# A change to a kernel

A Trainium2 kernel in raw Bass. Each change is traced through the code before it is run; then its result is given, and at the end why.

## The inputs

From the reference program:

~~~python
kernel_name = 'mk_metaformer_d2_conv_nchw512_r4_7f288f'
~~~

The reference program's inputs, by name, type and shape:

~~~text
x: float32 [8, 128, 16, 16]
L0_conv_w_qkv: float32 [384, 128, 1, 1]
L0_conv_w_dw: float32 [384, 1, 5, 5]
L0_conv_w_pw: float32 [384, 8, 1, 1]
L0_conv_w_proj: float32 [128, 256, 1, 1]
L0_conv_bn_gamma: float32 [128]
L0_conv_bn_beta: float32 [128]
L0_conv_bn_mean: float32 [128]
L0_conv_bn_var: float32 [128]
L0_ffn_gate_w: float32 [8, 128]
L0_ffn_w1: float32 [8, 128, 512]
L0_ffn_b1: float32 [8, 512]
L0_ffn_w2: float32 [8, 512, 128]
L0_ffn_b2: float32 [8, 128]
L1_conv_wq: float32 [128, 128]
L1_conv_bq: float32 [128]
L1_conv_wk: float32 [128, 128]
L1_conv_bk: float32 [128]
L1_conv_wv: float32 [128, 128]
L1_conv_bv: float32 [128]
L1_conv_wo: float32 [128, 128]
L1_conv_bo: float32 [128]
L1_ffn_router_w: float32 [16, 128]
L1_ffn_gate_w: float32 [16, 128, 256]
L1_ffn_up_w: float32 [16, 128, 256]
L1_ffn_down_w: float32 [16, 256, 128]
~~~

## The kernel

This version passes the check below. Parts that the changes do not touch are left out, as marked.

~~~python
from contextlib import ExitStack
import concourse.bass as bass
from concourse import mybir
F32 = mybir.dt.float32
F16 = mybir.dt.float16
I32 = mybir.dt.int32
ALU = mybir.AluOpType
ACT = mybir.ActivationFunctionType
AX = mybir.AxisListType
C = 128
B, HW = 8, 16
S = HW * HW
T = B * S
CH = 512
NCH = T // CH
TT = T // 128
# ... lines 17 to 27 left out
CWR = 3
# ... lines 29 to 32 left out
E0, F0 = 8, 512
E1, F1 = 16, 256
# ... lines 35 to 40 left out
UPS, HBUF, BEHIND = 4, 4, 4
EXPERT, BLOCK = 0, 1
NB = 2 * T // 128
# ... lines 44 to 48 left out
ATT_SCALE = float(C) ** -0.5
V_BANKS = (6, 7, 2, 3)
P_BANKS = (3, 6)
# ... lines 52 to 54 left out
def metaformer(nc, x, x_tok, qkv_w, taps_in, late_w, w1, w2, b2, up1, down1, out):
# ... lines 56 to 58 left out
    with ctx:
        def sb(name, shape, dt=F32, own=ctx):
            return own.enter_context(nc.sbuf_tensor(name, shape, dt))
        def sem(name):
            return ctx.enter_context(nc.semaphore(name))
        bank = [ctx.enter_context(nc.psum_tensor(f"bank{i}", [128, CH], F32)) for i in range(8)]
        ident = sb("ident", [128, 128])
        center = sb("center", [128, 128])
        mean_w = sb("mean_w", [128, 1])
        ones = sb("ones", [128, 128])
        before = sb("before", [128, 128], F16)
# ... lines 70 to 74 left out
        tok_w = sb("tok_w", [128, 2, C + E1])
# ... lines 76 to 80 left out
        eps = sb("eps", [128, 3])
        act_scratch = sb("act_scratch", [128, 1])
        (W_Q, W_K, W_V, W_P0, W_P1, W_AQ, W_AK, W_AV, W_AO, W_SM) = range(10)
        wT = sb("wT", [128, 10, 128])
        wq_raw = sb("wq_raw", [128, 3, 128])
        SM = {n: i for i, n in enumerate(
            ["gamma", "beta", "mean", "var", "bq", "bk", "bv", "bo"])}
        ROUT0, ROUT1 = 8, 8 + E0
# ... lines 89 to 94 stand in the diff
        wide = sb("wide", [128, 2 * T])
        xn, xc = wide[:, 0:T], wide[:, T:2 * T]
        y_acc = wide
        ln_sq = sb("ln_sq", [128, T])
        ln_r = sb("ln_r", [128, 2, TT])
        ln_diag = sb("ln_diag", [128, 2, 4, 128])
        tok_ss = sb("tok_ss", [128, TT])
        tok_std = sb("tok_std", [128, TT])
        x_stat = sb("x_stat", [128, TT, 6])
        x_mv = sb("x_mv", [128, TT, 2])
# ... lines 105 to 119 left out
        pair_w = sb("pair_w", [128, 2, TT])
        dest = [sb(f"dest{r}", [128, NB], I32) for r in range(2)]
        token = [sb(f"token{r}", [128, NB], I32) for r in range(2)]
        items = [sb(f"items{r}", [1, 2, NI1 + 1], I32) for r in range(2)]
        place_of = sb("place_of", [128, NB], I32)
# ... lines 125 to 138 left out
        mid_ctx = ExitStack()
        sq_q = sb("sq_q", [128, T], F32, mid_ctx)
        sq_k = sb("sq_k", [128, T], F32, mid_ctx)
        sq_vT = sb("sq_vT", [128, TT, 128], F32, mid_ctx)
        sq_p = sb("sq_p", [128, 3, 2, S], F32, mid_ctx)
# ... lines 144 to 150 stand in the diff
        b2_all = sb("b2_all", [128, E0 * C], F32, moe_ctx)
        hot_ctx = ExitStack()
        place_hot = sb("place_hot", [128, 128, 2 * TT], F16, hot_ctx)
        block_val = sb("block_val", [128, NB, 2 * TT], F16, hot_ctx)
        block_hot = sb("block_hot", [128, NB, 2 * TT], F16, hot_ctx)
# ... lines 156 to 171 left out
        x_spread, x_norm = sem("x_spread"), sem("x_norm")
        wq_mm, wq_ready = sem("wq_mm"), sem("wq_ready")
# ... lines 174 to 182 stand in the diff
        map_in = [sem(f"map_in{u}") for u in range(len(UNITS))]
        cw_built = [sem("cw_built_pool"), sem("cw_built_dve")]
# ... lines 185 to 187 left out
        nd_mm, den_step, att_div = sem("nd_mm"), sem("den_step"), sem("att_div")
        att_turned, att_out = sem("att_turned"), sem("att_out")
# ... lines 190 to 195 stand in the diff
        rt_weights, rt_totals, rt_tiles_in = sem("rt_weights"), sem("rt_totals"), sem("rt_tiles_in")
        acc_zero = sem("acc_zero")
        rt_inverse, rt_table = sem("rt_inverse"), sem("rt_table")
        rows_mm, rows_copied = sem("rows_mm"), sem("rows_copied")
# ... lines 200 to 202 left out
        y_weighed, y_added, y_turned, x_moe = sem("y_weighed"), sem("y_added"), sem("y_turned"), sem("x_moe")
# ... lines 204 to 215 left out
                m.y = sem(f"m{n}_y")
        moe = [Moe(0), Moe(1)]
# ... lines 218 to 225 stand in the diff
            return 6 + i % 2 if i < B else (6, 7, 3)[(i - B) % 3]
        def conv_send(queue, u, i, part=0, parts=1):
# ... lines 228 to 232 left out
        def build_weights(engine, u, i):
# ... lines 234 to 239 left out
            engine.tensor_tensor(
# ... lines 241 to 244 left out
                ALU.mult).then_inc(cw_built[i % 2], 1)
# ... lines 246 to 250 left out
        def engine_values(which, table, most):
            return nc.values_load_multi_w_load_instructions(
# ... lines 253 to 261 stand in the diff
            return bank[ROW_BANKS[r][i // 3]][:, (i % 3) * n:(i % 3 + 1) * n]
        ROW_GROUPS = [range(3 * g, min(3 * g + 3, TT)) for g in range(6)]
        def chunk(t, c, n=CH):
            return t[:, c * n:(c + 1) * n]
        def y_load(queue, r, k):
            queue.wait_ge(moe[r].scattered, 16 * NB)
# ... lines 268 to 272 left out
        def _(sp):
            def x_load(c):
                sp.dma_start(chunk(xs, c), chunk(x, c)).then_inc(x_in[c], 16)
            def xt_load(c):
                sp.dma_start(chunk(xc, c), chunk(x_tok, c)).then_inc(xt_in[c], 16)
# ... lines 278 to 333 left out
        def _(pool):
# ... lines 335 to 371 left out
            pool.wait_ge(tables, E1 + 10)
            pool.affine_select(out=end_cols[:, :, :], in_=end_cols[:, :, :], compare_op=ALU.is_gt, fill=0.0,
                               base=TT, pattern=[[-128, 2], [TT, E1]], channel_multiplier=-1).then_inc(tables, 1)
            for u in range(len(UNITS)):
# ... lines 376 to 381 left out
                if u == CWR + 1:
                    table(passed[:, :, :], [[128, NI1], [-128, E1 - 1]], 0, 0)
                    pool.wait_ge(tables, E1 + 14)
                    pool.affine_select(out=passed[:, :, :], in_=passed[:, :, :], compare_op=ALU.is_ge, fill=1e6,
                                       base=NB - 1, pattern=[[-1, NI1], [1, E1 - 1]], channel_multiplier=0)\
# ... lines 387 to 396 stand in the diff
                    pool.indirect_dma_start(
# ... lines 398 to 404 stand in the diff
                        out=y_dram[r], in_=y_acc[:, s * C:(s + 1) * C], in_offset=None,
                        out_offset=bass.IndirectOffsetOnAxis(ap=dest[r][:, s:s + 1], axis=0))\
                        .then_inc(m.scattered, 16)
            moe_pool(0, E0)
            moe_pool(1, E1)
        @block.scalar
        def _(act):
# ... lines 412 to 426 stand in the diff
            act.activation(wT[:, W_Q:W_V + 1, :], bank[7][:, 0:3 * 128].rearrange("p (j q) -> p j q", j=3), ACT.Copy)\
                .then_inc(wq_ready, 1)
# ... lines 429 to 433 left out
            for c in range(NCH + 2):
                if c < NCH:
                    tiles = slice(4 * c, 4 * c + 4)
                    act.wait_ge(x_aggr, 4 * c + 4)
                    act.activation(ln_r[:, 0, tiles], x_mv[:, tiles, 1], ACT.Sqrt, bias=eps[:, 0:1]).then_inc(x_root, 1)
# ... lines 439 to 441 left out
                    for i in range(4):
                        act.activation(ln_diag[:, c % 2, i, :], ident[:, :], ACT.Copy,
                                       scale=ln_r[:, 1, 4 * c + i:4 * c + i + 1]).then_inc(x_diag, 1)
# ... lines 445 to 504 left out
            def token_scales(r):
                E = (E0, E1)[r]
# ... lines 507 to 511 left out
                def roots(h):
                    act.wait_ge(tok_sqd, TT * r + 8 * h + 8)
                    act.activation(tok_std[:, 8 * h:8 * h + 8], tok_ss[:, 8 * h:8 * h + 8], ACT.Sqrt,
                                   scale=1.0 / C, bias=eps[:, 1:2]).then_inc(tok_root, 1)
# ... lines 516 to 524 left out
            def token_rows(r):
                for i in range(TT):
                    if i == 0:
                        act.wait_ge(tok_scale, r + 1)
                    act.activation(ln_sq[:, i * 128:(i + 1) * 128], row_tile(r, i)[:, 0:C], ACT.Copy,
                                   scale=tok_inv[:, i:i + 1]).then_inc(rows_copied, 1)
            def moe_act(r, E, NI):
# ... lines 532 to 541 stand in the diff
                    item_values(mybir.EngineType.Activation, r, EXPERT, NI, E - 1, es, LOADS * (n + 1))
                    if n < NI:
# ... lines 544 to 551 left out
                    if n >= 1:
# ... lines 553 to 559 left out
                        else:
                            act.wait_ge(m.up, j + 1)
                            if j >= HBUF:
# ... lines 563 to 569 stand in the diff
                    if i % 4 == 0:
# ... lines 571 to 582 stand in the diff
                    act.wait_ge(sq_qk_mm, 2 * c + j + 1)
                    act.activation(chunk(dst, c), bank[4 * j + c % 2][:, :], ACT.Identity,
                                   bias=vec(b)).then_inc(sq_qk_out, 1)
            for i in range(B + 2):
                if i < B:
# ... lines 588 to 593 left out
                    for j in range(2):
                        act.activation(sq_p[:, i % 3, j, :], bank[i % 3][:, j * S:(j + 1) * S], ACT.Exp,
                                       bias=st[:, 1, j:j + 1], scale=ATT_SCALE,
                                       accum_out=st[:, 2, j:j + 1]).then_inc(sq_exp, 1)
                if i >= 2:
                    k = i - 2
                    act.wait_ge(sq_turned, k + 1)
                    if k >= 2:
                        act.wait_ge(sq_mm, k - 1)
                    act.activation(sq_pT[:, k % 2, :, :],
                                   bank[P_BANKS[k % 2]][:, :].rearrange("p (m n) -> p m n", m=2),
                                   ACT.Copy).then_inc(sq_copied, 1)
            token_scales(1)
            token_rows(1)
            router_exp(1)
            moe_act(1, E1, NI1)
# ... lines 610 to 637 stand in the diff
                    dve.bn_stats(x_stat[:, i, :], xc[:, i * 128:(i + 1) * 128]).then_inc(x_stats, 1)
                for i in range(4 * c, 4 * c + 4):
                    dve.wait_ge(x_stats, i + 1)
                    dve.bn_aggr(x_mv[:, i, :], x_stat[:, i, :]).then_inc(x_aggr, 1)
            def x_inverse(c):
                dve.wait_ge(x_root, c + 1)
                dve.reciprocal(ln_r[:, 1, 4 * c:4 * c + 4], ln_r[:, 0, 4 * c:4 * c + 4]).then_inc(x_inv, 1)
            def x_scale(c):
                dve.wait_ge(x_in[c], 16)
                dve.wait_ge(x_spread, c + 1)
                dve.tensor_tensor(chunk(xn, c), chunk(xs, c), bank[4 + c % 3][:, :], ALU.mult).then_inc(x_norm, 1)
# ... lines 649 to 665 left out
            def divide(h, b):
# ... lines 667 to 670 left out
                dve.tensor_scalar(d0, nd[:, :, 128:128 + NH], DIV_EPS, None, ALU.add).then_inc(den_step, 1)
                dve.wait_ge(den_step, 2 * i + 1)
                dve.reciprocal(d1, d0).then_inc(den_step, 1)
# ... lines 674 to 684 left out
            for s in range(GU * len(UNITS)):
# ... lines 686 to 689 left out
                        .then_inc(q_relued, 1)
                if s == 11:
# ... lines 692 to 702 stand in the diff
                        mask(h, n - 1)
# ... lines 704 to 706 left out
            dve.reciprocal(bn[:, 1:2], bn[:, 0:1]).then_inc(bn_step, 1)
            dve.wait_ge(bn_step, 2)
            dve.tensor_tensor(bn[:, 2:3], vec("gamma"), bn[:, 1:2], ALU.mult).then_inc(bn_step, 1)
            dve.wait_ge(bn_step, 3)
            dve.tensor_tensor(bn[:, 3:4], vec("mean"), bn[:, 2:3], ALU.mult).then_inc(bn_step, 1)
            dve.wait_ge(bn_step, 4)
            dve.tensor_tensor(bn[:, 3:4], vec("beta"), bn[:, 3:4], ALU.subtract).then_inc(bn_step, 1)
            dve.wait_ge(bn_step, 5)
            dve.tensor_scalar(xs[:, :], xs[:, :], bn[:, 3:4], None, ALU.add).then_inc(bn_step, 1)
            for n in range(B + 6):
                if n >= 7 and n % 2 == 1:
# ... lines 718 to 721 left out
                    dve.scalar_tensor_tensor(out=chunk(xs, c), in0=bank[c][:, :], scalar=bn[:, 2:3],
                                             in1=chunk(xs, c), op0=ALU.mult, op1=ALU.add).then_inc(x1_ready, 1)
# ... lines 724 to 726 left out
            def step(ins):
                n_rt[0] += 1
                ins.then_inc(rt_chain, 1)
                dve.wait_ge(rt_chain, n_rt[0])
# ... lines 731 to 733 left out
            def router(r, E):
# ... lines 735 to 767 left out
                totals, prefix = (bank[b] for b in SLOT_BANKS[r])
# ... lines 769 to 784 left out
                dve.tensor_tensor(block_val[:, 0:NB, :], block_hot[:, 0:NB, :], pairs(pair_id[:, :, :], NB),
                                  ALU.mult).then_inc(rt_value, 1)
                for k in range(2):
                    dve.tensor_tensor(place_hot[:, :, k * TT:(k + 1) * TT], place_id[:, :, k * TT:(k + 1) * TT],
# ... lines 789 to 799 stand in the diff
                end_at = ends[:, 0:E - 1].unsqueeze(1).broadcast_to([128, NI, E - 1])
                step(dve.tensor_tensor(gone, end_at, passed[:, 0:NI, 0:E - 1], ALU.is_lt))
                step(dve.tensor_reduce(e_f, gone, AX.X, ALU.add))
                dve.tensor_copy(items[r][:, EXPERT, 0:NI], item[0:1, 0, 0:NI]).then_inc(rt_table, 1)
                step(dve.tensor_tensor(b_f, item_id[:, 0:NI], e_f, ALU.subtract))
# ... lines 805 to 810 stand in the diff
                e_f, b_f, first, count, mask = (item[:, i, 0:NI] for i in range(5))
                end_at = ends[:, 0:E - 1].unsqueeze(1).broadcast_to([128, NI, E - 1])
                step(dve.tensor_scalar(first, b_f, 128.0, col_id[:, :], ALU.mult, ALU.add))
                step(dve.tensor_tensor(gone, end_at, first.unsqueeze(2).broadcast_to([128, NI, E - 1]), ALU.is_le))
                step(dve.tensor_reduce(count, gone, AX.X, ALU.add))
                step(dve.tensor_tensor(mask, count, e_f, ALU.is_equal))
            def pair_weights(r):
# ... lines 818 to 821 left out
                dve.tensor_tensor(pair_w[:, 1, :], ex, pair_w[:, 0, :], ALU.mult).then_inc(rt_weights, 1)
            def moe_vector(r, E, NI, w_up):
# ... lines 824 to 826 left out
                dve.wait_ge(rt_table, 4 * (r + 1))
                place = []
                dve.wait_ge(acc_zero, r + 1)
                for n in range(NI + BEHIND):
# ... lines 831 to 835 left out
                    if 0 <= n - 1 < NI:
# ... lines 837 to 845 left out
                        else:
# ... lines 847 to 849 left out
                            dve.tensor_tensor(h_cols[:, j % HBUF, 0:F1], h_in[:, j % HBUF, 0:F1],
                                              bank[2 + j % UPS][:, F1:2 * F1], ALU.mult).then_inc(m.h_in, 1)
                    if n >= BEHIND:
# ... lines 853 to 859 left out
                        if r == 0:
                            part = y_part[:, j % 2, :]
                            dve.tensor_tensor(part, bank[6 + j % 2][:, 0:C], b2_all[:, bass.ds(ej * C, C)], ALU.add)\
                                .then_inc(m.part, 1)
                            dve.wait_ge(m.part, j + 1)
                        else:
# ... lines 866 to 892 stand in the diff
                                      AX.X, ALU.max).then_inc(sq_max, 1)
                if 1 <= i <= B:
# ... lines 895 to 897 left out
                    dve.reciprocal(st[:, 3, :], st[:, 2, :]).then_inc(sq_inv, 1)
                    dve.wait_ge(sq_inv, k + 1)
                    if k >= 2:
                        dve.wait_ge(sq_turned, k - 1)
                    for j in range(2):
                        dve.tensor_scalar(sq_pn[:, k % 2, j, :], sq_p[:, k % 3, j, :],
# ... lines 904 to 920 stand in the diff
            def keep_clock(b, n):
# ... lines 922 to 950 stand in the diff
                    pe.wait_ge(wq_ready, 1)
                elif n == 2:
                    pe.wait_ge(head_a, (3, 4, NCH + 1, NCH + 2)[c])
                pe.matmul(bank[HEAD_BANKS[n][c]][:, :], wT[:, W_Q + ORDER[n], :], chunk(xn, c), start=True, stop=True)\
# ... lines 955 to 973 left out
            def turn_kv(h, b):
# ... lines 975 to 977 left out
                for j in range(4):
                    kv = (heads_raw, heads_agg)[h][1 + j // 2]
                    mm = pe.transpose(bank[2 + i % 2][:, j * 128:(j + 1) * 128],
                                      kv[:, (j % 2) * 8:(j % 2) * 8 + 8, :, b], ident[:, :])
                mm.then_inc(kv_turned, 1)
            def kv_product(h, b):
# ... lines 984 to 989 left out
                for j in range(2):
                    mm = pe.matmul(bank[4 + i % 2][:, 0:129], kvT[:, i % 2, j, 0:128],
                                   kvT[:, i % 2, 2 + j, 0:129], start=(j == 0), stop=(j == 1))
                mm.then_inc(kv_mm, 1)
# ... lines 994 to 999 stand in the diff
                    pe.wait_ge(kv_copied, 2 * B)
# ... lines 1001 to 1003 left out
                for j in range(2):
                    mm = pe.matmul(bank[nd_bank(i)][:, j * n:(j + 1) * n],
                                   q_rows[:, b, 8 * j:8 * j + 8, :], kvm[:, b, :],
                                   start=True, stop=True)
                mm.then_inc(nd_mm, 1)
            def turn_rows(h, b):
# ... lines 1010 to 1014 left out
                for j in range(2):
                    mm = pe.transpose(bank[4 + (i + 1) % 2][:, S + j * 128:S + (j + 1) * 128],
                                      att_rows[:, i % 2, j, :], ident[:, :])
                mm.then_inc(att_turned, 1)
            stages = (turn_kv, kv_product, num_den, turn_rows)
            for s in range(GU * len(UNITS)):
                if s in (2, 3):
                    head(2, s)
                if s == 10:
# ... lines 1024 to 1033 stand in the diff
                        for i in range(2):
                            pe.wait_ge(conv_sent[i], 16 * GU * UPT)
# ... lines 1036 to 1048 left out
                for k in (2, 1, 3, 0, 4):
                    y0, y1 = max(0, EDGE - k), min(HW, HW + EDGE - k)
                    mm = pe.matmul(bank[b][:, i * 128 + y0 * B:i * 128 + y1 * B], cw[:, u % CWR, i, k, :],
                                   cmap[:, t, v * GU + i, (y0 + k - EDGE) * B:(y1 + k - EDGE) * B],
                                   start=(k == EDGE), stop=(k == 4))
                if i == GU - 1 or u == LAST:
                    mm.then_inc(conv_mm, 1)
            pe.wait_ge(att_out, B)
            pe.wait_ge(kv_copied, 2 * B)
            for c in (2, 1, 0):
                if c < 2:
                    pe.wait_ge(conv_copied, LAST + GU - c)
                pe.matmul(bank[c][:, :], wT[:, W_P0, :], chunk(att[0], c), start=True, stop=False)
# ... lines 1062 to 1068 stand in the diff
                mm.then_inc(rows_mm, 1)
            pe.wait_ge(router_out, 3)
# ... lines 1071 to 1085 left out
            def slots(r, E):
                totals, slot = (bank[b] for b in SLOT_BANKS[r])
# ... lines 1088 to 1104 left out
                for h in range(nh):
                    mm = pe.matmul(slot[:, 256:256 + E], tiles_in[:, h, :], end_cols[:, h, 0:E],
                                   start=(h == 0), stop=(h == nh - 1))
                mm.then_inc(rt_prefix, 1)
                pe.wait_ge(rt_value, r + 1)
                for i in range(2 * TT):
                    if i % TT == 0:
                        pe.wait_ge(rt_place, 2 * r + i // TT + 1)
                    mm = pe.matmul(totals[:, 0:NB], place_hot[:, :, i], block_val[:, 0:NB, i],
                                   start=(i == 0), stop=(i == 2 * TT - 1))
                mm.then_inc(rt_inverse, 1)
                pe.wait_ge(rows_copied, TT * (r + 1))
                keep_clock(2, 2)
            def moe_tensor(r, E, NI, w_down):
# ... lines 1119 to 1125 stand in the diff
                for n in range(NI + BEHIND):
                    item_values(mybir.EngineType.PE, r, BLOCK, NI, (NB - 1) * C + E - 1, place,
                                LOADS * (n + PE_FIRST))
                    if 0 <= n - 1 < NI:
                        j = n - 1
                        pe.wait_ge(m.w, j + 1)
                        pe.wait_ge(m.x_copied, min(j + 1, NB))
                        if j >= UPS:
                            pe.wait_ge(m.h_in, j - UPS + 1)
                        for i in range(UP // 128):
                            mm = pe.matmul(bank[2 + j % UPS][:, i * 128:(i + 1) * 128],
# ... lines 1137 to 1139 left out
                        mm.then_inc(m.up, 1)
                    for k in range(turned_by(n - 1) if n else 0, turned_by(n)):
                        pe.wait_ge(gathered[k % RING], 16 * ((r * NB + k) // RING) + 16)
                        if k >= 2:
                            pe.wait_ge(m.x_copied, k - 1)
                        pe.transpose(bank[k % 2][:, 0:128], x_rows[:, k % RING, :], ident[:, :]).then_inc(m.turned, 1)
                    if n >= BEHIND:
# ... lines 1147 to 1151 left out
                        for i in range(K):
                            mm = pe.matmul(bank[6 + j % 2][:, 0:C], h_cols[:, j % HBUF, i * 128:(i + 1) * 128],
                                           w_down[:, bass.ds(ej * (K * C) + i * C, C)],
                                           start=(i == 0), stop=(i == K - 1))
                        mm.then_inc(m.down, 1)
            def y_columns(r):
                def turn(c):
                    pe.wait_ge(y_added, TT * r + 4 * c + 4)
                    for i in range(4):
                        mm = pe.transpose(bank[c][:, i * 128:(i + 1) * 128],
                                          xc[:, (4 * c + i) * 128:(4 * c + i + 1) * 128], ident[:, :])
                    mm.then_inc(y_turned, 1)
                return turn
# ... lines 1165 to 1177 stand in the diff
                    mm = pe.matmul(bank[V_BANKS[g]][:, j * 128:(j + 1) * 128], xn[:, i * 128:(i + 1) * 128],
                                   wT[:, W_AV, :], start=True, stop=True)
                mm.then_inc(sq_v_mm, 1)
            def scores(b):
# ... lines 1182 to 1187 left out
                for j in range(2):
                    mm = pe.matmul(bank[b % 3][:, j * S:(j + 1) * S],
                                   sq_q[:, b * S + j * 128:b * S + (j + 1) * 128],
                                   sq_k[:, b * S:(b + 1) * S], start=True, stop=True)
                mm.then_inc(sq_s, 1)
            def turn_p(b):
                pe.wait_ge(sq_norm, 2 * (b + 1))
                if b >= 2:
                    pe.wait_ge(sq_copied, b - 1)
                for j in range(2):
                    for m in range(2):
                        mm = pe.transpose(bank[P_BANKS[b % 2]][:, m * S + j * 128:m * S + (j + 1) * 128],
                                          sq_pn[:, b % 2, j, m * 128:(m + 1) * 128], ident[:, :])
                mm.then_inc(sq_turned, 1)
            def weigh_v(b):
                pe.wait_ge(sq_copied, b + 1)
# ... lines 1204 to 1231 stand in the diff
                y_columns(1)(c)
_INS = ['x', 'L0_conv_w_qkv', 'L0_conv_w_dw', 'L0_conv_w_pw', 'L0_conv_w_proj', 'L0_conv_bn_gamma',
# ... lines 1234 to 1237 left out
def _laid_out(np, x, w_qkv, w_dw, w_pw, w_proj, bn_gamma, bn_beta, bn_mean, bn_var, gate_w, w1, b1, w2, b2,
# ... lines 1239 to 1253 left out
    rows = [v.reshape(1, C) for v in (bn_gamma, bn_beta, bn_mean, bn_var, bq, bk, bv, bo)]
# ... lines 1255 to 1279 left out
~~~

## The check

Each version is built for the chip and then run in the instruction-level simulator with its race detector on. The run must end, and the outputs must be finite and agree with the reference within bounds. A version can fail by a data race, a semaphore race, a deadlock, NaN or inf, wrong values, a read of memory that it has not written, or a refusal by the build. The simulator fills memory that was never written with NaN and refuses most reads of bytes that still belong to an earlier tile.

## Change 1, to the kernel above

~~~diff
--- before.py
+++ after.py
@@ -89,6 +89,7 @@
         B1ROW = ROUT1 + E1
         SMROWS = B1ROW + E0 * M0
         bn = sb("bn", [128, 4])
+        bvo = sb("bvo", [128, 1])
         def vec(name):
             return wT[:, W_SM, SM[name]:SM[name] + 1]
         xs = sb("xs", [128, T])
@@ -144,7 +145,6 @@
         sq_pn = sb("sq_pn", [128, 2, 2, S], F32, mid_ctx)
         sq_pT = sb("sq_pT", [128, 2, 2, S], F32, mid_ctx)
         sq_st = sb("sq_st", [128, 3, 4, 2], F32, mid_ctx)
-        sq_o = sb("sq_o", [128, B, S], F32, mid_ctx)
         mid_ctx.close()
         w_up0 = sb("w_up0", [128, E0 * F0], F32, moe_ctx)
         w_down0 = sb("w_down0", [128, E0 * M0 * C], F32, moe_ctx)
@@ -174,9 +174,8 @@
         norm_consts = sem("norm_consts")
         att_consts = sem("att_consts")
         bn_step = sem("bn_step")
-        ln_cent, ln_sqd = sem("ln_cent"), sem("ln_sqd")
-        ln_spread, ln_kept = sem("ln_spread"), sem("ln_kept")
-        ln_var, ln_root, ln_inv, ln_out = sem("ln_var"), sem("ln_root"), sem("ln_inv"), sem("ln_out")
+        ln_turned, ln_stats, ln_aggr = sem("ln_turned"), sem("ln_stats"), sem("ln_aggr")
+        ln_root, ln_inv, ln_spread, ln_out = sem("ln_root"), sem("ln_inv"), sem("ln_spread"), sem("ln_out")
         tables = sem("tables")
         qkv_mm, head_a, q_relued, q_copied = sem("qkv_mm"), sem("head_a"), sem("q_relued"), sem("q_copied")
         kv_ones = sem("kv_ones")
@@ -190,6 +189,7 @@
         proj_mm, x1_ready = sem("proj_mm"), sem("x1_ready")
         rt_chain, rt_diff, rt_exp = sem("rt_chain"), sem("rt_diff"), sem("rt_exp")
         router_mm, router_out = sem("router_mm"), sem("router_out")
+        wov_mm, wov_out = sem("wov_mm"), sem("wov_out")
         tok_logits, tok_sqd = sem("tok_logits"), sem("tok_sqd")
         tok_root, tok_scale = sem("tok_root"), sem("tok_scale")
         rt_mask, rt_prefix, rt_place, rt_value = sem("rt_mask"), sem("rt_prefix"), sem("rt_place"), sem("rt_value")
@@ -218,8 +218,8 @@
         sq_qk_mm, sq_qk_out, sq_v_mm, sq_v_out = sem("sq_qk_mm"), sem("sq_qk_out"), sem("sq_v_mm"), sem("sq_v_out")
         sq_s, sq_max, sq_nmax, sq_exp, sq_inv, sq_norm = (sem("sq_s"), sem("sq_max"), sem("sq_nmax"),
                                                           sem("sq_exp"), sem("sq_inv"), sem("sq_norm"))
-        sq_turned, sq_copied, sq_mm, sq_out = sem("sq_turned"), sem("sq_copied"), sem("sq_mm"), sem("sq_out")
-        wo_mm, x3_ready = sem("wo_mm"), sem("x3_ready")
+        sq_turned, sq_copied, sq_mm = sem("sq_turned"), sem("sq_copied"), sem("sq_mm")
+        x3_ready = sem("x3_ready")
         stored = sem("stored")
         block = ctx.enter_context(nc.Block())
         def nd_bank(i):
@@ -253,9 +253,8 @@
                 table, engines=(which,), min_val=0, max_val=most,
                 skip_runtime_bounds_check_because=IN_BOUNDS)[1]
         HEAD_BANKS = ((0, 1, 2, 3), (7, 5, 4, 6), (2, 3, 7, 5))
-        ROW_BANKS = ((0, 1, 6, 2, 7, 3), (2, 4, 5, 6, 3, 7))
+        ROW_BANKS = ((0, 1, 6, 2, 7, 3), (7, 2, 3, 6, 4, 5))
         SLOT_BANKS = ((4, 5), (0, 1))
-        WO_BANKS = (7, 7, P_BANKS[0], 7)
         Q_LEAD = 4
         def row_tile(r, i):
             n = C + (E0, E1)[r]
@@ -387,10 +386,10 @@
                         .then_inc(tables, 1)
             def moe_pool(r, E):
                 m = moe[r]
-                pool.wait_ge((x1_ready, x3_ready)[r], NCH)
+                pool.wait_ge((x1_ready, x3_ready)[r], (NCH, B)[r])
                 pool.memset(y_acc[:, :], 0.0).then_inc(acc_zero, 1)
                 pool.wait_ge(rows_out[r], 16 * NCH)
-                pool.wait_ge(rt_table, 4 * r + 1)
+                pool.wait_ge(rt_table, 4 * r + 3)
                 for j in range(NB):
                     if j >= RING:
                         pool.wait_ge(m.turned, j - RING + 1)
@@ -398,7 +397,7 @@
                         out=x_rows[:, j % RING, :], out_offset=None, in_=tok_dram[r],
                         in_offset=bass.IndirectOffsetOnAxis(ap=token[r][:, j:j + 1], axis=0))\
                         .then_inc(gathered[j % RING], 16)
-                pool.wait_ge(rt_table, 4 * r + 2)
+                pool.wait_ge(rt_table, 4 * r + 4)
                 for s in range(NB):
                     pool.wait_ge(m.y, s + E)
                     pool.indirect_dma_start(
@@ -412,15 +411,10 @@
             act.dma_start(wq_raw[:, :, :], qkv_w).then_inc(qkv_in, 16)
             def load_table(func):
                 act.activation(act_scratch[:, :], eps[:, 0:1], func)
-            def ln_roots(n, e):
-                load_table(ACT.Sqrt)
-                for c in range(NCH):
-                    act.wait_ge(ln_cent, NCH * n + c + 1)
-                    act.activation(chunk(ln_sq, c), bank[c][:, :], ACT.Square).then_inc(ln_sqd, 1)
-                for c in range(NCH):
-                    act.wait_ge(ln_var, NCH * n + c + 1)
-                    act.activation(ln_r[:, 0, 4 * c:4 * c + 4], bank[4 + c][:, 0:4], ACT.Sqrt,
-                                   bias=eps[:, e:e + 1]).then_inc(ln_root, 1)
+            def ln_root_of(c):
+                act.wait_ge(ln_aggr, 4 * c + 4)
+                act.activation(ln_r[:, 0, 4 * c:4 * c + 4], x_mv[:, 4 * c:4 * c + 4, 1], ACT.Sqrt, bias=eps[:, 0:1])\
+                    .then_inc(ln_root, 1)
             act.wait_ge(norm_consts, 9)
             load_table(ACT.Sqrt)
             act.wait_ge(wq_mm, 1)
@@ -532,10 +526,10 @@
                 m = moe[r]
                 if r == 0:
                     act.wait_ge(moe_w[0], 48)
-                    act.wait_ge(rt_table, 3)
+                    act.wait_ge(rt_table, 1)
                 else:
                     act.wait_ge(moe_w[1], 16 * 2 * W1_LOADS)
-                    act.wait_ge(rt_table, 7)
+                    act.wait_ge(rt_table, 5)
                 load_table((ACT.Gelu_apprx_tanh, ACT.Silu)[r])
                 es = []
                 for n in range(NI + 1):
@@ -563,7 +557,7 @@
                                 act.wait_ge(m.h_in, j - HBUF + 1)
                             act.activation(h_in[:, j % HBUF, 0:F1], bank[2 + j % UPS][:, 0:F1], ACT.Silu)\
                                 .then_inc(m.act, 1)
-            def weigh_first(r):
+            def weigh_first(r, behind=None):
                 y_load(act, r, 1)
                 act.wait_ge(rt_weights, r + 1)
                 for i in range(TT):
@@ -571,12 +565,15 @@
                         act.wait_ge(y_in[i // 4], 32 * (r + 1))
                     act.activation(xc[:, i * 128:(i + 1) * 128], xc[:, i * 128:(i + 1) * 128], ACT.Copy,
                                    scale=pair_w[:, 0, i:i + 1]).then_inc(y_weighed, 1)
+                    if behind and i % 4 == 3 and i > 3:
+                        behind(i // 4 - 1)
             token_scales(0)
             token_rows(0)
             router_exp(0)
             moe_act(0, E0, NI0)
-            weigh_first(0)
-            ln_roots(0, 0)
+            load_table(ACT.Sqrt)
+            weigh_first(0, ln_root_of)
+            ln_root_of(NCH - 1)
             load_table(ACT.Exp)
             for c in range(NCH):
                 for j, (dst, b) in enumerate(((sq_q, "bq"), (sq_k, "bk"))):
@@ -610,28 +607,6 @@
             weigh_first(1)
         @block.vector
         def _(dve):
-            def ln_scale(n):
-                for c in range(NCH):
-                    dve.wait_ge(ln_sqd, NCH * n + c + 1)
-                    dve.tensor_copy(chunk(xc, c), bank[c][:, :]).then_inc(ln_kept, 1)
-                for c in range(NCH + 1):
-                    if c < NCH:
-                        g = NCH * n + c
-                        std, inv = (ln_r[:, i, 4 * c:4 * c + 4] for i in range(2))
-                        dve.wait_ge(ln_root, g + 1)
-                        dve.reciprocal(inv, std).then_inc(ln_inv, 1)
-                        dve.wait_ge(ln_inv, 2 * g + 1)
-                        if c >= 2:
-                            dve.wait_ge(ln_spread, g - 1)
-                        dve.tensor_tensor(ln_diag[:, c % 2, :, :],
-                                          ident[:, :].unsqueeze(1).broadcast_to([128, 4, 128]),
-                                          inv.unsqueeze(2).broadcast_to([128, 4, 128]), ALU.mult)\
-                            .then_inc(ln_inv, 1)
-                    if c >= 1:
-                        g = NCH * n + c - 1
-                        dve.wait_ge(ln_spread, g + 1)
-                        dve.tensor_tensor(chunk(xn, c - 1), chunk(xc, c - 1), bank[3 + c][:, :], ALU.mult)\
-                            .then_inc(ln_out, 1)
             def x_stats_of(c):
                 dve.wait_ge(xt_in[c], 16)
                 for i in range(4 * c, 4 * c + 4):
@@ -692,11 +667,18 @@
                     dve.wait_ge(w_in, 16)
                     dve.wait_ge(router_mm, 1)
                     dve.tensor_copy(tok_w[:, 0, C:C + E0], bank[7][:, 0:E0])
-                    dve.tensor_copy(tok_w[:, 1, C:C + E1], bank[7][:, E0:E0 + E1]).then_inc(router_out, 1)
+                    dve.tensor_copy(tok_w[:, 1, C:C + E1], bank[7][:, E0:E0 + E1])
+                    dve.tensor_copy(wT[:, W_AQ:W_AK + 1, :],
+                                    bank[7][:, 128:384].rearrange("p (j q) -> p j q", j=2))
+                    dve.tensor_copy(wT[:, W_AV, :], bank[7][:, 384:512]).then_inc(router_out, 1)
                     for i in range(2):
                         dve.tensor_copy(tok_w[:, i, 0:C], center[:, :]).then_inc(router_out, 1)
                 if s % 2 == 1 and s // GU + CWR - 1 < len(UNITS):
                     build_weights(dve, s // GU + CWR - 1, s % GU)
+                if s == 14:
+                    dve.wait_ge(wov_mm, 1)
+                    dve.tensor_tensor(bvo[:, :], bank[7][:, 128:129], vec("bo"), ALU.add)
+                    dve.tensor_copy(wT[:, W_AV, :], bank[7][:, 0:128]).then_inc(wov_out, 1)
                 if s in STEPS:
                     h, n = STEPS[s]
                     if 0 <= n - 1 < B:
@@ -789,11 +771,6 @@
                                       place[:, 0, k, :].unsqueeze(1).broadcast_to([128, 128, TT]),
                                       ALU.is_equal).then_inc(rt_place, 1)
                 step(dve.tensor_copy(ends[:, 0:E], prefix[:, 256:256 + E]))
-                dve.wait_ge(rt_inverse, r + 1)
-                s = totals[:, 0:NB]
-                step(dve.tensor_copy(place_of[:, :], s))
-                dve.tensor_scalar(token[r][:, :], place_of[:, :], T - 1, None, ALU.bitwise_and).then_inc(rt_table, 1)
-                dve.tensor_scalar(dest[r][:, :], place_of[:, :], 2 * T - 1, None, ALU.bitwise_and).then_inc(rt_table, 1)
                 NI = item_count(E)
                 gone = beyond[:, 0:NI, 0:E - 1]
                 e_f, b_f, first, count, mask = (item[:, i, 0:NI] for i in range(5))
@@ -805,6 +782,10 @@
                 step(dve.tensor_scalar(item[0:1, 2, 0:NI], item[0:1, 1, 0:NI], float(NB - 1), 128.0, ALU.min, ALU.mult))
                 dve.tensor_tensor(items[r][:, BLOCK, 0:NI], item[0:1, 2, 0:NI], item[0:1, 0, 0:NI], ALU.add)\
                     .then_inc(rt_table, 1)
+                dve.wait_ge(rt_inverse, r + 1)
+                step(dve.tensor_copy(place_of[:, :], totals[:, 0:NB]))
+                dve.tensor_scalar(token[r][:, :], place_of[:, :], T - 1, None, ALU.bitwise_and).then_inc(rt_table, 1)
+                dve.tensor_scalar(dest[r][:, :], place_of[:, :], 2 * T - 1, None, ALU.bitwise_and).then_inc(rt_table, 1)
             def item_masks(r, E):
                 NI = item_count(E)
                 gone = beyond[:, 0:NI, 0:E - 1]
@@ -866,27 +847,53 @@
                             part = bank[6 + j % 2][:, 0:C]
                         dve.scalar_tensor_tensor(out=acc, in0=part, scalar=mask, in1=acc, op0=ALU.mult, op1=ALU.add)\
                             .then_inc(m.y, 1)
-            def moe_sum(r):
-                dve.wait_ge(rt_weights, r + 1)
-                for c in range(NCH + 1):
-                    for i in range(4 * c, min(4 * c + 4, TT)):
-                        rows = slice(i * 128, (i + 1) * 128)
-                        dve.wait_ge(y_weighed, TT * r + i + 1)
-                        dve.scalar_tensor_tensor(out=xc[:, rows], in0=ln_sq[:, rows], scalar=pair_w[:, 1, i:i + 1],
-                                                 in1=xc[:, rows], op0=ALU.mult, op1=ALU.add).then_inc(y_added, 1)
-                    if c >= 1:
-                        dve.wait_ge(y_turned, NCH * r + c)
-                        dve.tensor_tensor(chunk(xs, c - 1), chunk(xs, c - 1), bank[c - 1][:, :], ALU.add)\
-                            .then_inc(x_moe, 1)
+            def moe_sum(r, c):
+                for i in range(4 * c, 4 * c + 4):
+                    rows = slice(i * 128, (i + 1) * 128)
+                    dve.wait_ge(y_weighed, TT * r + i + 1)
+                    dve.scalar_tensor_tensor(out=xc[:, rows], in0=ln_sq[:, rows], scalar=pair_w[:, 1, i:i + 1],
+                                             in1=xc[:, rows], op0=ALU.mult, op1=ALU.add).then_inc(y_added, 1)
+            def moe_add(r, c):
+                dve.wait_ge(y_turned, NCH * r + c + 1)
+                dve.tensor_tensor(chunk(xs, c), chunk(xs, c), bank[c][:, :], ALU.add).then_inc(x_moe, 1)
+            def ln_stats_of(c):
+                dve.wait_ge(ln_turned, c + 1)
+                for i in range(4 * c, 4 * c + 4):
+                    dve.bn_stats(x_stat[:, i, :], bank[c][:, (i % 4) * 128:(i % 4 + 1) * 128]).then_inc(ln_stats, 1)
+                for i in range(4 * c, 4 * c + 4):
+                    dve.wait_ge(ln_stats, i + 1)
+                    dve.bn_aggr(x_mv[:, i, :], x_stat[:, i, :]).then_inc(ln_aggr, 1)
+            def ln_diagonals(c):
+                inv = ln_r[:, 1, 4 * c:4 * c + 4]
+                dve.wait_ge(ln_root, c + 1)
+                dve.reciprocal(inv, ln_r[:, 0, 4 * c:4 * c + 4]).then_inc(ln_inv, 1)
+                dve.wait_ge(ln_inv, 2 * c + 1)
+                if c >= 2:
+                    dve.wait_ge(ln_spread, c - 1)
+                dve.tensor_tensor(ln_diag[:, c % 2, :, :], ident[:, :].unsqueeze(1).broadcast_to([128, 4, 128]),
+                                  inv.unsqueeze(2).broadcast_to([128, 4, 128]), ALU.mult).then_inc(ln_inv, 1)
+            def ln_scale(c):
+                dve.wait_ge(ln_spread, c + 1)
+                dve.tensor_tensor(chunk(xn, c), chunk(xs, c), bank[4 + c][:, :], ALU.mult).then_inc(ln_out, 1)
             router(0, E0)
             moe_vector(0, E0, NI0, w_up0)
-            moe_sum(0)
-            ln_scale(0)
+            dve.wait_ge(rt_weights, 1)
+            for c in range(NCH + 3):
+                if c < NCH:
+                    moe_sum(0, c)
+                if 1 <= c <= NCH:
+                    moe_add(0, c - 1)
+                if c >= 3:
+                    ln_scale(c - 3)
+                if 2 <= c < NCH + 2:
+                    ln_diagonals(c - 2)
+                if 1 <= c <= NCH:
+                    ln_stats_of(c - 1)
             for g in range(4):
                 dve.wait_ge(sq_v_mm, g + 1)
                 dve.tensor_copy(sq_vT[:, 4 * g:4 * g + 4, :],
                                 bank[V_BANKS[g]][:, :].rearrange("p (j q) -> p j q", j=4)).then_inc(sq_v_out, 1)
-            for i in range(B + 6):
+            for i in range(B + 3):
                 if i < B:
                     dve.wait_ge(sq_s, i + 1)
                     dve.tensor_reduce(sq_st[:, i % 3, 0, :], bank[i % 3][:, :].rearrange("p (j m) -> p j m", j=2),
@@ -904,17 +911,18 @@
                                           st[:, 3, j:j + 1], None, ALU.mult).then_inc(sq_norm, 1)
                 if 3 <= i < B + 3:
                     k = i - 3
+                    image = xs[:, k * S:(k + 1) * S]
                     dve.wait_ge(sq_mm, k + 1)
-                    dve.tensor_scalar(sq_o[:, k, :], bank[4 + k % 2][:, 0:S], vec("bv"), None, ALU.add)\
-                        .then_inc(sq_out, 1)
-                if i >= 7 and i % 2 == 1:
-                    c = (i - 7) // 2
-                    dve.wait_ge(wo_mm, c + 1)
-                    dve.scalar_tensor_tensor(out=chunk(xs, c), in0=bank[WO_BANKS[c]][:, :], scalar=vec("bo"),
-                                             in1=chunk(xs, c), op0=ALU.add, op1=ALU.add).then_inc(x3_ready, 1)
+                    dve.scalar_tensor_tensor(out=image, in0=bank[4 + k % 2][:, 0:S], scalar=bvo[:, :], in1=image,
+                                             op0=ALU.add, op1=ALU.add).then_inc(x3_ready, 1)
             router(1, E1)
             moe_vector(1, E1, NI1, w_up1)
-            moe_sum(1)
+            dve.wait_ge(rt_weights, 2)
+            for c in range(NCH + 1):
+                if c < NCH:
+                    moe_sum(1, c)
+                if c >= 1:
+                    moe_add(1, c - 1)
         @block.tensor
         def _(pe):
             pe.wait_ge(norm_consts, 9)
@@ -922,29 +930,16 @@
                 for _ in range(n):
                     pe.matmul(bank[b][:, :], ident[:, :], ones[:, :].unsqueeze(1).broadcast_to([128, 4, 128]),
                               start=True, stop=True)
-            def layer_norm(n, ready, before, after):
-                for c in range(NCH + 1):
-                    if c < NCH:
-                        before(c)
-                    if c >= 1:
-                        pe.wait_ge(*ready(c - 1))
-                        pe.matmul(bank[c - 1][:, :], center[:, :], chunk(xs, c - 1), start=True, stop=True)\
-                            .then_inc(ln_cent, 1)
-                for c in range(NCH):
-                    pe.wait_ge(ln_sqd, NCH * n + c + 1)
-                    for i in range(4):
-                        mm = pe.matmul(bank[4 + c][:, i:i + 1], ln_sq[:, (4 * c + i) * 128:(4 * c + i + 1) * 128],
-                                       mean_w[:, :], start=True, stop=True)
-                    mm.then_inc(ln_var, 1)
-                for c in range(NCH + 1):
-                    if c < NCH:
-                        pe.wait_ge(ln_inv, 2 * (NCH * n + c) + 2)
-                        pe.matmul(bank[4 + c][:, :], ones[:, :],
-                                  ln_diag[:, c % 2, :, :].rearrange("p j q -> p (j q)"),
-                                  start=True, stop=True).then_inc(ln_spread, 1)
-                    if c >= 1:
-                        pe.wait_ge(ln_out, NCH * n + c)
-                        after(c - 1)
+            def turn_new(c):
+                pe.wait_ge(x_moe, c + 1)
+                for i in range(4 * c, 4 * c + 4):
+                    mm = pe.transpose(bank[c][:, (i % 4) * 128:(i % 4 + 1) * 128], xs[:, i * 128:(i + 1) * 128],
+                                      ident[:, :])
+                mm.then_inc(ln_turned, 1)
+            def ln_spread_of(c):
+                pe.wait_ge(ln_inv, 2 * c + 2)
+                pe.matmul(bank[4 + c][:, :], ones[:, :], ln_diag[:, c % 2, :, :].rearrange("p j q -> p (j q)"),
+                          start=True, stop=True).then_inc(ln_spread, 1)
             def head(n, c):
                 if n == 0:
                     pe.wait_ge(x_norm, c + 1)
@@ -994,6 +989,8 @@
             def num_den(h, b):
                 i = h * B + b
                 pe.wait_ge(kv_masked, i + 1)
+                if i == 1:
+                    pe.wait_ge(wov_out, 1)
                 if h == 1:
                     pe.wait_ge(q_copied, b + 1)
                 if i == B + 2:
@@ -1024,10 +1021,16 @@
                     pe.wait_ge(w_in, 16)
                     pe.wait_ge(head_a, 3 * NCH)
                     pe.matmul(bank[7][:, 0:E0 + E1], center[:, :], wT[:, W_SM, ROUT0:ROUT0 + E0 + E1],
-                              start=True, stop=True).then_inc(router_mm, 1)
+                              start=True, stop=True)
+                    pe.matmul(bank[7][:, 128:384], center[:, :], wT[:, W_AQ:W_AK + 1, :].rearrange("p j q -> p (j q)"),
+                              start=True, stop=True)
+                    pe.matmul(bank[7][:, 384:512], wT[:, W_AV, :], center[:, :], start=True, stop=True)\
+                        .then_inc(router_mm, 1)
                 if s == 12:
                     pe.wait_ge(q_relued, 1)
                     pe.wait_ge(router_out, 1)
+                    pe.matmul(bank[7][:, 0:128], wT[:, W_AV, :], wT[:, W_AO, :], start=True, stop=True)
+                    pe.matmul(bank[7][:, 128:129], wT[:, W_AO, :], vec("bv"), start=True, stop=True).then_inc(wov_mm, 1)
                 if s in STEPS:
                     h, n = STEPS[s]
                     if (h, n) == (1, 0):
@@ -1062,7 +1065,7 @@
             for i in range(2):
                 pe.wait_ge(conv_sent[i], CONV_SENT[i])
             def token_rows(r, g):
-                pe.wait_ge((x1_ready, x3_ready)[r], ROW_GROUPS[g][-1] // 4 + 1)
+                pe.wait_ge((x1_ready, x3_ready)[r], ROW_GROUPS[g][-1] // (4, 2)[r] + 1)
                 for i in ROW_GROUPS[g]:
                     mm = pe.matmul(row_tile(r, i), xs[:, i * 128:(i + 1) * 128], tok_w[:, r, 0:C + (E0, E1)[r]],
                                    start=True, stop=True)
@@ -1119,7 +1122,7 @@
                 m = moe[r]
                 K = (M0, 2)[r]
                 UP = (F0, 2 * F1)[r]
-                pe.wait_ge(rt_table, 4 * (r + 1))
+                pe.wait_ge(rt_table, 4 * r + 2)
                 pe.wait_ge(moe_w[r], 16 * (3, 2 * W1_LOADS)[r])
                 pe.wait_ge(rows_copied, TT * (r + 1))
                 place = []
@@ -1165,13 +1168,25 @@
             slots(0, E0)
             moe_tensor(0, E0, NI0, w_down0)
             keep_clock(0, 4)
+            QK_BANKS = ((0, 4), (1, 5), (0, 4), (1, 5))
             def queries_keys(c):
+                pe.wait_ge(ln_out, (3, 4, 4, 4)[c])
+                pe.wait_ge(ln_aggr, TT)
                 for j in range(2):
                     if c >= 2:
                         pe.wait_ge(sq_qk_out, 2 * (c - 2) + j + 1)
-                    pe.matmul(bank[4 * j + c % 2][:, :], wT[:, W_AQ + j, :], chunk(xn, c),
+                    pe.matmul(bank[QK_BANKS[c][j]][:, :], wT[:, W_AQ + j, :], chunk(xn, c),
                               start=True, stop=True).then_inc(sq_qk_mm, 1)
-            layer_norm(0, lambda c: (x_moe, c + 1), before=y_columns(0), after=queries_keys)
+            y_turn = y_columns(0)
+            for c in range(NCH + 2):
+                if c < NCH:
+                    y_turn(c)
+                if 1 <= c <= NCH:
+                    turn_new(c - 1)
+                if c >= 2:
+                    ln_spread_of(c - 2)
+            for c in range(NCH):
+                queries_keys(c)
             for g in range(4):
                 for j in range(4):
                     i = 4 * g + j
@@ -1204,28 +1219,20 @@
                 if b == 0:
                     pe.wait_ge(sq_v_out, 4)
                 if b >= 2:
-                    pe.wait_ge(sq_out, b - 1)
+                    pe.wait_ge(x3_ready, b - 1)
                 for m in range(2):
                     mm = pe.matmul(bank[4 + b % 2][:, 0:S], sq_vT[:, 2 * b + m, :], sq_pT[:, b % 2, m, :],
                                    start=(m == 0), stop=(m == 1))
                 mm.then_inc(sq_mm, 1)
-            for i in range(B + 5):
+            for i in range(B + 3):
                 if i < B:
                     scores(i)
                 if 2 <= i < B + 2:
                     turn_p(i - 2)
                 if 3 <= i < B + 3:
                     weigh_v(i - 3)
-                if i >= 6 and i % 2 == 0:
-                    c = (i - 6) // 2
-                    pe.wait_ge(sq_out, 2 * c + 2)
-                    if c in (1, 3):
-                        pe.wait_ge(x3_ready, (c + 1) // 2)
-                    pe.matmul(bank[WO_BANKS[c]][:, :], wT[:, W_AO, :],
-                              sq_o[:, 2 * c:2 * c + 2, :].rearrange("p b s -> p (b s)"), start=True, stop=True)\
-                        .then_inc(wo_mm, 1)
-                    if c == 2:
-                        token_rows(1, 0)
+                if i == B + 2:
+                    token_rows(1, 0)
             slots(1, E1)
             moe_tensor(1, E1, NI1, w_down1)
             for c in range(NCH):
~~~

### Trace

1. Inventory, in diff order.
- `bvo` [128,1] is added; `sq_o` [128,B,S] leaves `mid_ctx`.
- Semaphores: `ln_cent`, `ln_sqd`, `ln_kept`, `ln_var`, `sq_out` and `wo_mm` go; `ln_turned`, `ln_stats`, `ln_aggr`, `wov_mm` and `wov_out` come.
- `ROW_BANKS[1]` becomes (7,2,3,6,4,5); `WO_BANKS` goes.
- Pool waits `x3_ready` 8, `rt_table` 4r+3 and 4r+4. ACT waits `rt_table` 1/5, PE 4r+2.
- ACT: `ln_root_of`, interleaved in `weigh_first`.
- DVE: `ln_scale` loops replaced; weight copies at s == 11 and s == 14; `place_of`, `token`, `dest` move after `items`; `moe_sum` is split; the x3 update is per image.
- PE: `layer_norm` replaced; weight products at s == 10 and 12; `num_den` waits at i == 1; `token_rows` divisor; `queries_keys`; the output projection goes.

2. Is the folded algebra right? A matmul gives lhsT.T @ rhs. `center` with wT[W_AQ:W_AK+1] gives center·Wq and center·Wk, still [in,out], so a later product with xs·rstd equals the product with the centred input. `wT[:, W_AV, :]` as lhsT with `center` gives [vout,in]. At s == 12 that is lhsT against `W_AO` [vout,out], giving [in,out], which fits the later V matmul with `xn` as lhsT. The bias is Wo·bv + bo, and softmax rows sum to 1, so one constant `bvo` per output channel is exact. The values agree.

3. Bank 7 at s == 10 to 14. Writes are columns 0:24, 128:384 and 384:512, each its own start=True group, none accumulating. By the Trainium skill's PSUM page `first_mm` clears bits, not data, so the three results coexist. DVE waits `router_mm` 1, put on the last matmul; MATMULs complete in order. PE at s == 12 waits `router_out` 1, put on the last of the four bank-7 copies, and then rewrites 0:129. DVE at s == 14 waits `wov_mm` 1 before reading and before overwriting W_AV, so PE's read of the old W_AV is complete. `bvo` takes one PSUM and one SBUF input, which is legal; the write is fp32 to SBUF.

4. Can the new wait close a cycle? `num_den(0,1)` uses bank 7 (6 + i % 2) and waits `wov_out` 1. DVE reaches s == 14 if its earlier steps do not need `num_den(0,1)`. The first attention wait, `q_relued`, stands at PE s == 12. If `STEPS` starts there, `num_den(0,1)` falls at s = 15 or later, after DVE's s == 14 block. `STEPS` is left out, so a start two steps earlier cannot be excluded by a printed line; a cycle would then need DVE's s = 13 step to wait for that same product. This stays open as a residual risk.

5. `bvo` has no increment of its own, yet is a pointer scalar later. The next DVE copy increments `wov_out`, PE waits it in `num_den` at i == 1, and DVE's x3 update waits `sq_mm` from PE. DVE is strict FIFO, so the copy's increment covers the earlier `bvo` write too, and the read comes behind this chain of waits. W_AV read by V follows the same `wov_out` wait.

6. New layer-norm pipeline, first trip. DVE c=0: `moe_sum` gives `y_added` 4. PE c=0 turns into bank 0, `y_turned` 1. ACT goes on to i=7, increments `y_weighed` to 8, then waits `ln_aggr` 4. DVE c=1: sums 5 to 8, `moe_add(0)`, then waits `ln_turned` 1. PE c=1: `y_turn(1)` has `y_added` 8, `turn_new(0)` has `x_moe` 1. Stats bring `ln_aggr` to 4, which releases ACT.

7. Middle and last trips. DVE c=2: sums to 12 (ACT i=11 follows root 0), `moe_add(1)`, diagonals 0 with `ln_root` 1 bring `ln_inv` to 2, and stats 1 wait `ln_turned` 2. PE c=2 does `y_turn(2)`, `turn_new(1)`, then spread 0. DVE c=3 scales 0 on `ln_spread` 1 and diagonals 1 on root 2 (`ln_aggr` 8, done). DVE c=4: diagonals 2 need root 3 (ACT i=15, `ln_aggr` 12) and `ln_spread` 1. Stats 3 need PE c=4's `turn_new(3)`. DVE c=5 needs root 4, the ACT call after the loop on `ln_aggr` 16. PE c=5 spreads 3; DVE c=6 scales 3. No cycle.

8. Banks there. Bank c: y turn, read by `moe_add`, rewritten by `turn_new` after `x_moe` c+1, read by `bn_stats`. `queries_keys` waits `ln_aggr` 16 before banks 0 and 1. Banks 4 to 7 hold spreads; bank 4 is rewritten after `ln_out` 3, bank 5 after 4. `QK_BANKS` matches ACT's `bank[4 * j + c % 2]`. V banks 6 and 7 come after `ln_out` 4, banks 2 and 3 after `ln_aggr` 16.

9. SBUF hazards. `xn` overlays `y_acc`; its write comes after `y_load` waited all scatters, through `y_in` and `y_weighed`. `ln_scale(c)` reads xs written by `moe_add(c)` on DVE: the chain `x_moe`, `ln_turned`, `ln_stats`, `ln_aggr`, `ln_root`, `ln_inv`, `ln_spread` orders it. `ln_diag` is double-buffered, with `ln_spread` c−1 waited. Each `bn_aggr` waits its `ln_stats`.

10. `rt_table` now counts EXPERT 1, BLOCK 2, token 3, dest 4. ACT reads EXPERT on 1, PE BLOCK on 2, Pool token on 3 and dest on 4: consistent for r=1 with +4. All increments come from DVE in order.

11. PE no longer waits for DVE's read of `totals`. r=0: `totals` is bank 4, rewritten by the up matmul at j=2, which waits `m.x_copied` 3. That needs transposes, hence `gathered`, hence Pool's `rt_table` 3, after `step` on `place_of`. r=1: `totals` is bank 0, rewritten by transpose k=0 after its `gathered` wait, same chain. The prefix bank is read before EXPERT. The suspicion of a collision is answered by `gathered`.

12. Per-image x3. `weigh_v(b)` waits `x3_ready` b−1 for bank 4 + b%2: b=2 waits 1, b=7 waits 6. Token group 0 (tiles 0 to 2) waits 2//2+1 = 2 images; tiles 12 to 14 wait 8, tile 15 waits 8. Bank 7 was last V's, covered by `sq_v_out` 4. Banks 2, 3 and 6 were scores and P, covered by `sq_copied` 8 in `weigh_v(7)`. Banks 4 and 5 are covered by `x3_ready` 8. Three 144-column tiles take 432 of 512. Pool's `x3_ready` 8 also lies after all xn reads.

13. Space. `sq_o` was the last `mid_ctx` tensor, so its removal shifts nothing before it; `bvo` adds little. The total cannot be formed from the printed lines, and 8 KiB of the overlay leaves.

14. Weighing. No fault stands on printed lines. The riskiest new access is PE's reuse of the `totals` bank after the weaker `rt_table` wait, closed by `pe.wait_ge(gathered[k % RING], ...)` and `pe.wait_ge(m.x_copied, min(j + 1, NB))`. The remaining doubt is a hang from `wov_out` if the unseen `STEPS` starts early. The forecast is a pass.

Verdict before the run: it passes the check (chance of passing: 80 in 100).

### Result

The version passed the check. It also gave the right result on a Trainium2 chip.

## Why change 1 passed

A near version failed with a data race:

~~~text
PsumBankConflict: PSUM bank conflict (core 0): DVE READ(bank4) and the earlier PE WRITE(bank4) both use PSUM bank 4, partitions 0-31, and nothing orders them: the earlier instruction is PE instruction #964 and engine DVE is only synchronized with PE instructions through #956.
Prior Instruction I-8133 :  PE Matmult out=[dt.float32@bank4_set+288:[[512, 128], [1, 144]]] in=[dt.float32@tok_w_set+144:[[288, 128], [1, 144]], dt.float32@xs_set+640:[[2048, 128], [1, 128]]] start_tensor_calc=True stop_tensor_calc=True tile_size=(128, 128) tile_position=(0, 0)  update:S[rows_mm]++1
[cut]
~~~

From that version to this one:

~~~diff
--- before.py
+++ after.py
@@ -254,5 +254,5 @@
                 skip_runtime_bounds_check_because=IN_BOUNDS)[1]
         HEAD_BANKS = ((0, 1, 2, 3), (7, 5, 4, 6), (2, 3, 7, 5))
-        ROW_BANKS = ((0, 1, 6, 2, 7, 3), (2, 4, 5, 6, 3, 7))
+        ROW_BANKS = ((0, 1, 6, 2, 7, 3), (7, 2, 3, 6, 4, 5))
         SLOT_BANKS = ((4, 5), (0, 1))
         Q_LEAD = 4
~~~

The easiest place to break was the second router's row products. Images are now folded into `xs` straight from `bank[4 + k % 2]`, so PSUM banks 4 and 5 stay in use until images 6 and 7 are read. `weigh_v(7)` waits only `x3_ready` 6.

`ROW_BANKS[1]` = (7, 2, 3, 6, 4, 5) keeps this right. Banks 4 and 5 serve groups 4 and 5, whose last tiles 14 and 15 wait 14//2+1 = 8 and 15//2+1 = 8. Groups 0 to 3 use banks 7, 2, 3 and 6, whose readers have finished.

The near version had (2, 4, 5, 6, 3, 7). The message's PE write to bank 4 at 288 = 2·144, reading `xs` at 640 = 5·128, is tile 5 of group 1. That group waits only 5//2+1 = 3. The unordered DVE read is likely image 6: if printed matmuls are consecutive, #964 is tile 5 and #956 ends `weigh_v(6)`.

The old kernel had the same tuple. There PE waited `sq_out` 2·3+2 = 8 before the attention loop ended, and that wait is gone.

The deciding rule is in the message and the PSUM skill page: two engines may not touch one bank and quadrant unordered.

The trace in hindsight. The forecast was right, and step 12 decided it: it recounted the waits of the row groups and closed banks 4 and 5 by `x3_ready` 8, exactly where the near version raced. Step 14 ranked the `totals` bank as riskiest; step 11's closing through `gathered` holds. Step 4 rested on the left-out `STEPS`, and the pass settles its doubt about a hang. Step 13 could not total the space; the build accepted it.

To carry over. When a wait on all outputs is replaced by finer per-image waits, recheck, for each later writer of the freed PSUM banks, that the count it waits for covers the last reader of that very bank.
